# First trip of the software-pipelined image and frequency loops written out through a shared `pairs` helper

A Trainium2 kernel in raw Bass, reviewed for correctness before it was run.

## The reference

~~~python
import numpy as np
import jax
import jax.numpy as jnp
def _softmax(x, axis=-1):
    return jax.nn.softmax(x, axis=axis)
def _gelu(x):
    return jax.nn.gelu(x, approximate=True)
def _silu(x):
    return jax.nn.silu(x)
def _sigmoid(x):
    return jax.nn.sigmoid(x)
def _layernorm(x, axis=-1, eps=1e-5):
    m = jnp.mean(x, axis=axis, keepdims=True)
    v = jnp.var(x, axis=axis, keepdims=True)
    return (x - m) / jnp.sqrt(v + eps)
def _scatter_add(tgt, idx, src, axis=0):
    return tgt.at[idx].add(src)
def _segment_sum(src, seg, n):
    return jax.ops.segment_sum(src, seg, n)
kernel_name = 'mk_conv_preact_d4_conv_nchw64_3fa3f0'
def setup_inputs(seed: int = 0):
    np.random.seed(seed)
    _w = jnp.asarray
    def _rec_inputs():
        import jax
        import jax.numpy as jnp
        _gk = jax.random.key(seed)
        x = -8.268e-05 + 0.9999 * jax.random.normal(jax.random.fold_in(_gk, 1), (32, 64, 112, 112), jnp.float32)
        return x
    x = _rec_inputs()
    def _L0_conv_setup():
        import jax, jax.numpy as jnp
        import numpy as np
        key = jax.random.key(seed)
        k1, k2 = jax.random.split(key)
        x = jax.random.normal(k1, (64, 64, 112, 112), dtype=jnp.float32)
        weight = jax.random.normal(k2, (64, 64, 3, 3), dtype=jnp.float32) * 0.1
        alpha = jnp.ones((64, 1, 1), dtype=jnp.float32)
        return {'x': x, 'weight': weight, 'alpha': alpha}
    _L0_conv_all = _L0_conv_setup()
    _L0_conv_in = {k: v for k, v in _L0_conv_all.items() if k in ('weight', 'alpha', )}
    del _L0_conv_all
    def _L1_conv_setup():
        import jax, jax.numpy as jnp
        import numpy as np
        key = jax.random.key(seed)
        k1, k2 = jax.random.split(key)
        x = jax.random.normal(k1, (8, 64, 256, 512), dtype=jnp.float32)
        weight = jax.random.normal(k2, (64, 64, 64, 64, 2), dtype=jnp.float32) * 0.01
        return {'x': x, 'weight': weight}
    _L1_conv_all = _L1_conv_setup()
    _L1_conv_in = {k: v for k, v in _L1_conv_all.items() if k in ('weight', )}
    del _L1_conv_all
    def _L2_conv_setup():
        import jax, jax.numpy as jnp
        import numpy as np
        PADDING = (3, 3)
        STRIDE = (1, 1)
        key = jax.random.key(seed)
        k1, k2, k3 = jax.random.split(key, 3)
        B, Cin, H, W = (16, 64, 256, 256)
        Cout, kH, kW = (64, 7, 7)
        signal = jax.random.normal(k1, (B, Cin, H, W), dtype=jnp.float32)
        weight = jax.random.normal(k2, (Cout, Cin, kH, kW), dtype=jnp.float32) * 0.02
        bias = jax.random.normal(k3, (Cout,), dtype=jnp.float32) * 0.02
        return {'signal': signal, 'weight': weight, 'bias': bias}
    _L2_conv_all = _L2_conv_setup()
    _L2_conv_in = {k: v for k, v in _L2_conv_all.items() if k in ('weight', 'bias', )}
    del _L2_conv_all
    def _L3_conv_setup():
        import jax, jax.numpy as jnp
        import numpy as np
        WS = 8
        NH = 8
        DIM = 64
        HD = DIM // NH
        FF = 3
        KS = 5
        EPS = 1e-06
        def _norm(t):
            return jnp.sqrt(jnp.sum(t * t, axis=-1, keepdims=True))
        key = jax.random.key(seed)
        ks = jax.random.split(key, 9)
        B, C, H, W = (8, DIM, 256, 256)
        x = jax.random.normal(ks[0], (B, C, H, W), dtype=jnp.float32)
        qkv_w = jax.random.normal(ks[1], (3 * C, C), dtype=jnp.float32) * 0.02
        qkv_b = jax.random.normal(ks[2], (3 * C,), dtype=jnp.float32) * 0.02
        proj_w = jax.random.normal(ks[3], (C, C), dtype=jnp.float32) * 0.02
        proj_b = jax.random.normal(ks[4], (C,), dtype=jnp.float32) * 0.02
        scale = jax.random.normal(ks[5], (1, 1, C), dtype=jnp.float32) * 0.02
        pos_enc = jax.random.normal(ks[6], (1, WS * WS, C), dtype=jnp.float32) * 0.02
        dwc_w = jax.random.normal(ks[7], (HD, 1, KS, KS), dtype=jnp.float32) * 0.02
        dwc_b = jax.random.normal(ks[8], (HD,), dtype=jnp.float32) * 0.02
        return {'x': x, 'qkv_w': qkv_w, 'qkv_b': qkv_b, 'proj_w': proj_w, 'proj_b': proj_b, 'scale': scale, 'pos_enc': pos_enc, 'dwc_w': dwc_w, 'dwc_b': dwc_b}
    _L3_conv_all = _L3_conv_setup()
    _L3_conv_in = {k: v for k, v in _L3_conv_all.items() if k in ('qkv_w', 'qkv_b', 'proj_w', 'proj_b', 'scale', 'pos_enc', 'dwc_w', 'dwc_b', )}
    del _L3_conv_all
    return {
        "x": x,
        "L0_conv_weight": _L0_conv_in["weight"],
        "L0_conv_alpha": _L0_conv_in["alpha"],
        "L1_conv_weight": _L1_conv_in["weight"],
        "L2_conv_weight": _L2_conv_in["weight"],
        "L2_conv_bias": _L2_conv_in["bias"],
        "L3_conv_qkv_w": _L3_conv_in["qkv_w"],
        "L3_conv_qkv_b": _L3_conv_in["qkv_b"],
        "L3_conv_proj_w": _L3_conv_in["proj_w"],
        "L3_conv_proj_b": _L3_conv_in["proj_b"],
        "L3_conv_scale": _L3_conv_in["scale"],
        "L3_conv_pos_enc": _L3_conv_in["pos_enc"],
        "L3_conv_dwc_w": _L3_conv_in["dwc_w"],
        "L3_conv_dwc_b": _L3_conv_in["dwc_b"],
    }
def reference(x, L0_conv_weight, L0_conv_alpha, L1_conv_weight, L2_conv_weight, L2_conv_bias, L3_conv_qkv_w, L3_conv_qkv_b, L3_conv_proj_w, L3_conv_proj_b, L3_conv_scale, L3_conv_pos_enc, L3_conv_dwc_w, L3_conv_dwc_b):
    import jax
    import jax.numpy as jnp
    def _L0_conv_ref(x, weight, alpha):
        import jax, jax.numpy as jnp
        import numpy as np
        x_bin = jnp.sign(x)
        w_tern = jnp.round(jnp.tanh(weight))
        out = jax.lax.conv_general_dilated(x_bin, w_tern, window_strides=(1, 1), padding=((1, 1), (1, 1)), dimension_numbers=('NCHW', 'OIHW', 'NCHW'))
        return out * alpha
    def _L1_conv_ref(x, weight):
        import jax, jax.numpy as jnp
        import numpy as np
        B, C, H, W = x.shape
        O = weight.shape[1]
        x_ft = jnp.fft.rfft2(x, norm='ortho')
        full_w = x_ft.shape[-1]
        mlat = min(weight.shape[2], H // 2)
        mlon = min(weight.shape[3], full_w)
        xt = x_ft[:, :, :mlat, :mlon]
        w = jax.lax.complex(weight[:, :, :mlat, :mlon, 0], weight[:, :, :mlat, :mlon, 1])
        out_ft = jnp.einsum('bchw,cohw->bohw', xt, w)
        out_ft_full = jnp.zeros((B, O, H, full_w), dtype=out_ft.dtype)
        out_ft_full = out_ft_full.at[:, :, :mlat, :mlon].set(out_ft)
        return jnp.fft.irfft2(out_ft_full, s=(H, W), norm='ortho')
    def _L2_conv_ref(signal, weight, bias):
        import jax, jax.numpy as jnp
        import numpy as np
        PADDING = (3, 3)
        STRIDE = (1, 1)
        ph, pw = PADDING
        sh, sw = STRIDE
        kH, kW = (weight.shape[-2], weight.shape[-1])
        sig = jnp.pad(signal, ((0, 0), (0, 0), (ph, ph), (pw, pw)))
        Hp, Wp = (sig.shape[-2], sig.shape[-1])
        X = jnp.fft.rfftn(sig, axes=(-2, -1))
        K = jnp.fft.rfftn(weight, s=(Hp, Wp), axes=(-2, -1))
        Y = jnp.einsum('bchw,ochw->bohw', X, jnp.conj(K))
        y = jnp.fft.irfftn(Y, s=(Hp, Wp), axes=(-2, -1))
        out = y[..., :Hp - kH + 1:sh, :Wp - kW + 1:sw]
        out = out + bias[None, :, None, None]
        return out
    def _L3_conv_ref(x, qkv_w, qkv_b, proj_w, proj_b, scale, pos_enc, dwc_w, dwc_b):
        import jax, jax.numpy as jnp
        import numpy as np
        WS = 8
        NH = 8
        DIM = 64
        HD = DIM // NH
        FF = 3
        KS = 5
        EPS = 1e-06
        def _norm(t):
            return jnp.sqrt(jnp.sum(t * t, axis=-1, keepdims=True))
        B, C, H, W = x.shape
        xw = x.reshape(B, C, H // WS, WS, W // WS, WS)
        xw = xw.transpose(0, 2, 4, 3, 5, 1).reshape(-1, WS * WS, C)
        Bw, N, _ = xw.shape
        qkv = xw @ qkv_w.T + qkv_b
        q, k, v = jnp.split(qkv, 3, axis=-1)
        k = k + pos_enc
        q = jax.nn.relu(q) + EPS
        k = jax.nn.relu(k) + EPS
        sc = jax.nn.softplus(scale)
        q = q / sc
        k = k / sc
        qn, kn = (_norm(q), _norm(k))
        q = q ** FF
        k = k ** FF
        q = q / _norm(q) * qn
        k = k / _norm(k) * kn
        q = q.reshape(Bw, N, NH, HD).transpose(0, 2, 1, 3)
        k = k.reshape(Bw, N, NH, HD).transpose(0, 2, 1, 3)
        v = v.reshape(Bw, N, NH, HD).transpose(0, 2, 1, 3)
        kmean = k.mean(axis=2, keepdims=True)
        z = 1.0 / (jnp.einsum('bhnd,bhmd->bhnm', q, kmean) + EPS)
        s = N ** (-0.5)
        kv = jnp.einsum('bhnd,bhne->bhde', k * s, v * s)
        out = jnp.einsum('bhnd,bhde->bhne', q, kv) * z
        out = out.transpose(0, 2, 1, 3).reshape(Bw, N, C)
        vimg = v.reshape(Bw * NH, WS, WS, HD).transpose(0, 3, 1, 2)
        pad = KS // 2
        dwc = jax.lax.conv_general_dilated(vimg, dwc_w, window_strides=(1, 1), padding=[(pad, pad), (pad, pad)], feature_group_count=HD)
        dwc = dwc + dwc_b[None, :, None, None]
        dwc = dwc.reshape(Bw, C, N).transpose(0, 2, 1)
        out = out + dwc
        out = out @ proj_w.T + proj_b
        xr = out.reshape(B, H // WS, W // WS, WS, WS, C)
        xr = xr.transpose(0, 5, 1, 3, 2, 4).reshape(B, C, H, W)
        return xr
    def _gn(v, G=32, eps=1e-5):
        B_, C_, H_, W_ = v.shape
        g = v.reshape(B_, G, C_ // G, H_, W_)
        m = jnp.mean(g, axis=(2, 3, 4), keepdims=True)
        s = jnp.var(g, axis=(2, 3, 4), keepdims=True)
        return ((g - m) / jnp.sqrt(s + eps)).reshape(v.shape)
    def _ln_c(v, eps=1e-6):
        m = jnp.mean(v, axis=1, keepdims=True)
        s = jnp.var(v, axis=1, keepdims=True)
        return (v - m) / jnp.sqrt(s + eps)
    def _ln_t(v, eps=1e-5):
        m = jnp.mean(v, axis=-1, keepdims=True)
        s = jnp.var(v, axis=-1, keepdims=True)
        return (v - m) / jnp.sqrt(s + eps)
    def _to_tokens(v):
        B_, C_, H_, W_ = v.shape
        return v.reshape(B_, C_, H_ * W_).transpose(0, 2, 1)
    def _from_tokens(t, like):
        B_, C_, H_, W_ = like.shape
        return t.transpose(0, 2, 1).reshape(B_, C_, H_, W_)
    x = x + _L0_conv_ref(_gn(x), L0_conv_weight, L0_conv_alpha)
    x = x + _L1_conv_ref(_gn(x), L1_conv_weight)
    x = x + _L2_conv_ref(_gn(x), L2_conv_weight, L2_conv_bias)
    x = x + _L3_conv_ref(_gn(x), L3_conv_qkv_w, L3_conv_qkv_b, L3_conv_proj_w, L3_conv_proj_b, L3_conv_scale, L3_conv_pos_enc, L3_conv_dwc_w, L3_conv_dwc_b)
    return x
_drawn_inputs = setup_inputs
def setup_inputs(seed=0):
    import zlib
    import numpy as np
    out = dict(_drawn_inputs(seed))
    spreads = {'L0_conv_alpha': (1.0, 0.2)}
    factors = {'L2_conv_bias': 4.422,
     'L3_conv_qkv_w': 8.0,
     'L3_conv_qkv_b': 8.0,
     'L3_conv_proj_w': 8.0,
     'L3_conv_proj_b': 4.39,
     'L3_conv_scale': 8.0,
     'L3_conv_pos_enc': 8.0,
     'L3_conv_dwc_w': 8.0,
     'L3_conv_dwc_b': 8.0}
    for name, (base, spread) in spreads.items():
        noise = np.random.default_rng([zlib.crc32(name.encode()), seed]).standard_normal(out[name].shape)
        drawn = base * np.exp(spread * noise) if base else spread * noise
        out[name] = jnp.asarray(drawn.astype(out[name].dtype))
    for name, factor in factors.items():
        out[name] = (out[name] * factor).astype(out[name].dtype)
    return out
~~~

## The kernel before

This version passed the check below.

Parts that the change does not touch are left out, as marked.

~~~python
from contextlib import ExitStack
import numpy as np
import concourse.bass as bass
from concourse import mybir
ALU = mybir.AluOpType
ACT = mybir.ActivationFunctionType
AX = mybir.AxisListType
F32 = mybir.dt.float32
F16 = mybir.dt.float16
BF16 = mybir.dt.bfloat16
P = 128
C = 64
H = W = 112
J = H // 2
PIX = J * W
KH = H // 2
KW = W // 2 + 1
KP = KH // 2
FR = 2 * KW
FP = 128
ROWS = 4
CHUNKS = J // ROWS
N4 = ROWS * W
BANK = 512
GN_EPS = 1e-5
def wait(eng, sem, value):
    if isinstance(value, int) and value <= 0:
        return
    eng.wait_ge(sem, value)
    if eng.engine in (mybir.EngineType.SP, mybir.EngineType.Pool) and not isinstance(value, int):
        eng.nop(nofuse=True)
def wait_apart(eng, sem, value):
    wait(eng, sem, value)
    if not isinstance(value, int):
        eng.nop(nofuse=True)
class Chain:
    def __init__(self, eng, sem, per, n):
        self.eng, self.sem, self.at = eng, sem, n * per
    def __call__(self, ins):
        ins.then_inc(self.sem, 1)
        self.at = self.at + 1
        self.eng.wait_ge(self.sem, self.at)
def constants():
    k, w = np.arange(KH), np.arange(KW)
    n = np.arange(H)
    ang = 2 * np.pi * np.outer(n, k) / H
    fwd_h = (np.stack([np.cos(ang), -np.sin(ang)], -1).reshape(H, 2 * KH) / H).reshape(J, 2, -1).transpose(1, 0, 2)
    fwd_h = fwd_h.reshape(H, -1)
    aw = 2 * np.pi * np.outer(n, w) / W
    fwd_w = np.concatenate([
        np.stack([np.cos(aw), -np.sin(aw)], -1).reshape(W, FR),
        np.stack([np.sin(aw), np.cos(aw)], -1).reshape(W, FR)], 1)
    inv_h = np.zeros((P, 2, H))
    inv_h[0:KH, 0], inv_h[64:64 + KH, 0] = np.cos(ang).T, -np.sin(ang).T
    inv_h[0:KH, 1], inv_h[64:64 + KH, 1] = np.sin(ang).T, np.cos(ang).T
    inv_w = np.zeros((P, W))
    twice = np.where((w == 0) | (w == W // 2), 1.0, 2.0)[:, None] / W
    inv_w[0:KW], inv_w[64:64 + KW] = np.cos(aw).T * twice, -np.sin(aw).T * twice
    p = np.arange(P)
    group = ((p[:, None] % C) // 2 == (p[None, :] % C) // 2) / 4.0
    head = (p[:, None] // 8 == p[None, :] // 8) / 64.0
    tok = np.arange(P)
    win, y, x = tok // 64, tok % 64 // 8, tok % 8
    taps = np.zeros((P, 25, P))
    for t in range(25):
        ok = ((win[:, None] == win[None, :]) & (y[:, None] == y[None, :] + t // 5 - 2)
              & (x[:, None] == x[None, :] + t % 5 - 2))
        taps[:, t] = ok
    made = dict(fwd_h=fwd_h, fwd_w=fwd_w, inv_h=inv_h.reshape(P, 2 * H), inv_w=inv_w, group=group,
                head=head, ident=np.eye(P), taps=taps.reshape(P, 25 * P))
    return {k: np.ascontiguousarray(v, np.float32) for k, v in made.items()}
def overlapped(eng, images, prep, conv, rest):
    prep(0, 0)
    prep(1, 1)
    conv(0, 0)
    if images > 2:
        with eng.Fori(0, images // 2 - 1) as t:
            for odd in range(2):
                prep(2 * t + (2 + odd), odd)
                conv(2 * t + (1 + odd), 1 - odd)
                rest(2 * t + odd, odd)
    conv(images - 1, 1)
    rest(images - 2, 0)
    rest(images - 1, 1)
def local_conv_and_forward_dft(nc, B, x, weight, alpha, cst, x1, xf):
    with ExitStack() as ctx:
        sb = lambda name, shape, dt=F32: ctx.enter_context(nc.sbuf_tensor("a_" + name, shape, dt))
        sem = lambda name: ctx.enter_context(nc.semaphore("a_" + name))
        ps = ctx.enter_context(nc.psum_tensor("a_ps", [P, 8, BANK], F32))
        xc = sb("xc", [P, 2, J, W])
        x1s = sb("x1s", [P, J, W])
        signs = sb("signs", [P, 2, J + 1, W + 2], BF16)
        xh = sb("xh", [P, C, W])
        yw = sb("yw", [P, 2, KH, C])
        freq = sb("freq", [P, KP, FP])
        wraw = sb("wraw", [C, C, 9])
        wpos = sb("wpos", [C, C, 9])
        wtern = sb("wtern", [C, C, 9])
        wst = sb("wst", [P, 2, 3, 2, C], BF16)
        ident = sb("ident", [P, P])
        group = sb("group", [P, P])
        fh = sb("fh", [H, 2 * KH])
        fw = sb("fw", [W, 2, FR])
        alph = sb("alph", [P, 1])
        bn = sb("bn", [P, CHUNKS, 6])
        mv = sb("mv", [P, 2])
        stx = sb("stx", [P, 2, 2])
        sty = sb("sty", [P, 2, 2])
# ... lines 109 to 122 left out
        conv_done = sem("conv_done")
        x1_done = sem("x1_done")
        x1_out = sem("x1_out")
        x1_stats = sem("x1_stats")
# ... lines 127 to 131 left out
        dft_done = sem("dft_done")
        dft_copied = sem("dft_copied")
        dc_done = sem("dc_done")
        freq_out = sem("freq_out")
        prep_at, conv_at, rest_at = sem("prep_at"), sem("conv_at"), sem("rest_at")
        PREP_LINKS, CONV_LINKS, REST_LINKS = 3, 3, 3
        GROUPS = C // 4 + KP // 4
        block = ctx.enter_context(nc.Block())
        @block.sync
        def _(sp):
            for dst, src in ((wraw[:], weight.rearrange("o c h w -> o c (h w)")), (ident[:], cst["ident"]),
                             (group[:], cst["group"]), (fh[:], cst["fwd_h"]),
                             (fw[:], cst["fwd_w"].rearrange("h (r f) -> h r f", r=2)),
                             (alph[0:C], alpha), (alph[C:P], alpha)):
                sp.dma_start(dst, src).then_inc(cst_in, 16)
            def load(n, odd):
                for hp in range(2):
                    src = x[bass.ds(n, 1)].rearrange("b c (j hp) w -> hp (b c) j w", hp=2)[hp]
                    sp.dma_start(xc[C * hp:C * hp + C, odd], src).then_inc(x_in[odd], 16)
            def turn(n):
                wait(sp, x1_out, 16 * (n + 1))
                wait(sp, dft_done, n * GROUPS)
                for hp in range(2):
                    src = x1[bass.ds(n, 1)].rearrange("b hp c j w -> hp (b j) c w")[hp]
                    sp.dma_start(xh[J * hp:J * hp + J], src).then_inc(xh_in, 16)
            load(0, 0)
            load(1, 1)
            if B > 2:
                with sp.Fori(0, B // 2 - 1) as t:
                    for odd in range(2):
                        wait(sp, x1_done, (2 * t + (odd + 1)) * CHUNKS)
                        load(2 * t + (2 + odd), odd)
                        turn(2 * t + odd)
            turn(B - 2)
            turn(B - 1)
        @block.gpsimd
        def _(pool):
            pool.memset(signs[:], 0.0)
            pool.memset(freq[:], 0.0)
            pool.memset(wst[:], 0.0).then_inc(pads, 1)
            def store_x1(n):
                wait(pool, x1_done, (n + 1) * CHUNKS)
                dst = x1[bass.ds(n, 1)].rearrange("b hp c j w -> (b hp c) j w")
                pool.dma_start(dst, x1s[:]).then_inc(x1_out, 16)
            def store_freq(n):
                wait(pool, dft_copied, (n + 1) * GROUPS)
                wait(pool, dc_done, n + 1)
                dst = xf[:, :, bass.ds(n, 1)].rearrange("k p b f -> p k (b f)")
                pool.dma_start(dst, freq[:]).then_inc(freq_out, 16)
            overlapped(pool, B, lambda n, odd: None, lambda n, odd: store_x1(n), lambda n, odd: store_freq(n))
            pool.wait_ge(x1_out, 16 * B)
            pool.wait_ge(freq_out, 16 * B)
        @block.vector
        def _(dve):
            EDGE = 0.5493061443340549
            dve.wait_ge(cst_in, 16 * 7)
            dve.tensor_scalar(wpos[:], wraw[:], EDGE, None, ALU.is_gt).then_inc(w_tern, 1)
            dve.tensor_scalar(wtern[:], wraw[:], -EDGE, None, ALU.is_lt).then_inc(w_tern, 1)
            dve.wait_ge(w_tern, 2)
            dve.tensor_tensor(wtern[:], wpos[:], wtern[:], ALU.subtract).then_inc(w_tern, 1)
# ... lines 192 to 198 left out
            def moments(st, link):
                dve.nop(nofuse=True)
                link(dve.bn_aggr(mv[:], bn[:]))
                link(dve.tensor_copy(st[:, 0:1], mv[:, 0:1]))
                return dve.scalar_tensor_tensor(st[:, 1:2], mv[:, 0:1], mv[:, 0:1], mv[:, 1:2],
                                                ALU.mult, ALU.add)
            def prep(n, odd):
                link = Chain(dve, prep_at, PREP_LINKS, n)
                wait(dve, x_in[odd], 16 * (n + (2 - odd)))
# ... lines 208 to 210 left out
                moments(stx[:, odd], link).then_inc(x_stats, 1)
            def conv(n, odd):
                link = Chain(dve, conv_at, CONV_LINKS, n)
                wait(dve, x1_out, 16 * n)
                for c in range(CHUNKS):
                    wait(dve, conv_done, n * CHUNKS + (c + 1))
                    dve.scalar_tensor_tensor(
                        x1s[:, ROWS * c:ROWS * c + ROWS].rearrange("p a w -> p (a w)"), ps[:, c % 3, 0:N4],
                        alph[:], xc[:, odd, ROWS * c:ROWS * c + ROWS].rearrange("p a w -> p (a w)"),
                        ALU.mult, ALU.add).then_inc(x1_done, 1)
                wait(dve, x1_done, (n + 1) * CHUNKS)
                for c in range(CHUNKS):
                    ins = dve.bn_stats(bn[:, c], x1s[:, ROWS * c:ROWS * c + ROWS].rearrange("p a w -> p (a w)"))
                link(ins)
                moments(sty[:, odd], link).then_inc(x1_stats, 1)
            def rest(n, odd):
                link = Chain(dve, rest_at, REST_LINKS, n)
                wait(dve, x1_group, n + 1)
# ... lines 229 to 239 left out
                dve.tensor_tensor(freq[0:C, 0, 0:1], freq[0:C, 0, 0:1], dc[0:C], ALU.add).then_inc(dc_done, 1)
            overlapped(dve, B, prep, conv, rest)
        @block.scalar
        def _(act):
            act.wait_ge(pads, 1)
            def prep(n, odd):
                wait(act, x_mean, n + 1)
                act.activation(negm[:, odd:odd + 1], ps[:, 3, 0:1], ACT.Copy, scale=-1.0).then_inc(neg_mean, 1)
# ... lines 248 to 251 left out
                act.activation(signs[0:C, odd, 1:J + 1, 1:W + 1], xc[C:P, odd], ACT.Sign,
                               bias=negm[C:P, odd:odd + 1]).then_inc(signed, 1)
            def rest(n, odd):
                wait(act, x1_var, n + 1)
                act.activation(rstd[:], gst[:, 3:4], ACT.Sqrt).then_inc(x1_std, 1)
# ... lines 257 to 270 left out
        def _(pe):
# ... lines 272 to 276 left out
            pe.wait_ge(w_put, 6)
            def prep(n, odd):
                wait(pe, x_stats, n + 1)
                wait(pe, neg_mean, n)
                pe.matmul(ps[:, 3, 0:2], group[:], stx[:, odd], start=True, stop=True,
                          skip_group_check=True).then_inc(x_mean, 1)
            def conv(n, odd):
                wait(pe, signed, 2 * (n + 1))
                for c in range(CHUNKS):
                    wait(pe, x1_done, n * CHUNKS + max(c - 2, 0))
                    for t in range(6):
                        pr, kx = divmod(t, 3)
# ... lines 289 to 291 left out
                    ins.then_inc(conv_done, 1)
            def rest(n, odd):
                wait(pe, x1_stats, n + 1)
                wait(pe, x1_var, n)
                pe.matmul(ps[:, 7, 0:2], group[:], sty[:, odd], start=True, stop=True,
                          skip_group_check=True).then_inc(x1_group, 1)
                wait(pe, xh_in, 32 * (n + 1))
                for g in range(C // 4):
                    wait(pe, dft_copied, n * GROUPS + max(g - 2, 0))
                    for c in range(4):
                        ins = pe.matmul(ps[0:W, 4 + g % 3, H * c:H * c + H], xh[0:H, 4 * g + c], fh[:],
                                        start=(c == 0), stop=(c == 3), skip_group_check=True)
                    ins.then_inc(dft_done, 1)
                for g in range(KP // 4):
                    wait(pe, dft_copied, n * GROUPS + (C // 4 if g == 0 else C // 4 + g - 2))
                    for k in range(4 * g, 4 * g + 4):
                        for r in range(2):
                            ins = pe.matmul(ps[:, 4 + (C // 4 + g) % 3, FR * (k % 4):FR * (k % 4) + FR],
                                            yw[0:W, r, 2 * k:2 * k + 2].rearrange("w k c -> w (k c)"), fw[:, r],
                                            start=(k % 4 == 0 and r == 0), stop=(k % 4 == 3 and r == 1),
                                            skip_group_check=True)
                    ins.then_inc(dft_done, 1)
            overlapped(pe, B, prep, conv, rest)
def mix_frequencies(nc, B, weight, xf, yf):
    with ExitStack() as ctx:
        sb = lambda name, shape, dt=F32: ctx.enter_context(nc.sbuf_tensor("b_" + name, shape, dt))
        sem = lambda name: ctx.enter_context(nc.semaphore("b_" + name))
        ps = ctx.enter_context(nc.psum_tensor("b_ps", [P, 8, BANK], F32))
# ... lines 320 to 329 left out
        PER = min(BANK // (2 * B), 8)
        GROUPS = -(-KW // PER)
        block = ctx.enter_context(nc.Block())
        @block.sync
        def _(sp):
            def load(k, odd):
                for half in range(2):
                    wait(sp, mixed[half], (k - 1) * GROUPS)
                src = weight.rearrange("c o (k two) w r -> two k c o w r", two=2)
                for half in range(2):
                    sp.dma_start(wt[C * half:C * half + C, odd],
                                 src[half, bass.ds(k, 1)].rearrange("k c o w r -> (k c) o (w r)")
                                 ).then_inc(loaded[odd], 16)
                sp.dma_start(xs[:, odd], xf[bass.ds(k, 1)].rearrange("k p b f -> (k p) (b f)")).then_inc(loaded[odd], 16)
            load(0, 0)
            load(1, 1)
            with sp.Fori(0, KP // 2 - 1) as t:
                for odd in range(2):
                    load(2 * t + (2 + odd), odd)
        @block.gpsimd
        def _(pool):
            pool.memset(ys[:], 0.0).then_inc(padded, 1)
            def turn(k, odd):
                wait(pool, loaded[odd], 24 * (k + (2 - odd)))
                for half in range(2):
                    wait_apart(pool, mixed[half], (k - 1) * GROUPS)
                pool.tensor_scalar(xj[:, odd, :, 0:KW, 0], xs[:, odd, :, 0:KW, 1], -1.0, None, ALU.mult).then_inc(turned, 1)
                pool.tensor_copy(xj[:, odd, :, 0:KW, 1], xs[:, odd, :, 0:KW, 0]).then_inc(turned, 1)
            def store(k, odd):
                for half in range(2):
                    wait(pool, copied[half], (k + 1) * GROUPS)
                pool.dma_start(yf[bass.ds(k, 1)].rearrange("k p b f -> (k p) (b f)"), ys[:, odd]
                               ).then_inc(stored[odd], 16)
            turn(0, 0)
            with pool.Fori(0, KP // 2 - 1) as t:
                for odd in range(2):
                    turn(2 * t + (1 + odd), 1 - odd)
                    store(2 * t + odd, odd)
            turn(KP - 1, 1)
            store(KP - 2, 0)
            store(KP - 1, 1)
            for odd in range(2):
                pool.wait_ge(stored[odd], 16 * (KP // 2))
        def take(eng, copy, half):
            def body(k, odd):
                wait(eng, stored[odd], 8 * (k - odd))
                for g in range(GROUPS):
                    lo, hi = g * PER, min(g * PER + PER, KW)
                    wait(eng, mixed[half], k * GROUPS + (g + 1))
                    copy(ys[C * half:C * half + C, odd, :, lo:hi].rearrange("p b w r -> p w b r"),
                         ps[C * half:C * half + C, 4 * half + g % 4, 0:2 * B * (hi - lo)].rearrange(
                             "p (w b r) -> p w b r", b=B, r=2)).then_inc(copied[half], 1)
            eng.wait_ge(padded, 1)
            body(0, 0)
            body(1, 1)
            with eng.Fori(1, KP // 2) as t:
                for odd in range(2):
                    body(2 * t + odd, odd)
        @block.scalar
        def _(act):
            take(act, lambda o, i: act.activation(o, i, ACT.Copy), 0)
        @block.vector
        def _(dve):
            take(dve, lambda o, i: dve.tensor_copy(o, i), 1)
        @block.tensor
        def _(pe):
            def body(k, odd):
                wait(pe, loaded[odd], 24 * (k + (2 - odd)))
                wait(pe, turned, 2 * (k + 1))
                for g in range(GROUPS):
                    lo, hi = g * PER, min(g * PER + PER, KW)
                    for half in range(2):
                        rows = slice(C * half, C * half + C)
                        wait_apart(pe, copied[half], k * GROUPS + (g - 3))
                        for f in range(lo, hi):
                            at = 2 * B * (f - lo)
                            for r, src in ((0, xs), (1, xj)):
                                ins = pe.matmul(ps[rows, 4 * half + g % 4, at:at + 2 * B], wt[rows, odd, :, f, r],
                                                src[rows, odd, :, f], start=(f == lo and r == 0),
                                                stop=(f == hi - 1 and r == 1), skip_group_check=True)
                        ins.then_inc(mixed[half], 1)
            body(0, 0)
            body(1, 1)
            with pe.Fori(1, KP // 2) as t:
                for odd in range(2):
                    body(2 * t + odd, odd)
WS = 8
TOK = WS * WS
A7 = H // (2 * WS)
Q7 = W // (2 * WS)
QTOK = Q7 * 2 * TOK
CONV_MMS = 28 * 3
NCH = 15
EPS = 1e-6
def prepare_weights(nc, args, cst, to):
    with ExitStack() as ctx:
        sb = lambda name, shape, dt=F32: ctx.enter_context(nc.sbuf_tensor("w_" + name, shape, dt))
        sem = lambda name: ctx.enter_context(nc.semaphore("w_" + name))
        ps = ctx.enter_context(nc.psum_tensor("w_ps", [P, 8, BANK], F32))
# ... lines 429 to 446 left out
        LOADS = [
# ... lines 448 to 464 left out
        @block.sync
        def _(sp):
            for dst, src in LOADS:
                if len(src.shape) == 1:
                    src = src.rearrange("(c i) -> c i", i=1)
                sp.dma_start(dst, src).then_inc(loaded, 16)
        @block.gpsimd
        def _(pool):
# ... lines 473 to 483 left out
        def _(pe):
# ... lines 485 to 495 left out
            pe.matmul(ps[:, 7, 0:1], to["wproj"][:].rearrange("p r c -> p (r c)"), sbias[:],
                      start=True, stop=True).then_inc(bias_sum, 1)
        @block.vector
        def _(dve):
            link = Chain(dve, dve_at, 0, 0)
            dve.wait_ge(loaded, 16 * len(LOADS))
            link(dve.tensor_reduce(top[:], conv_w[:].rearrange("p c t -> p (c t)"), AX.X, ALU.max,
                                   apply_absolute_value=True))
            link(dve.tensor_scalar(top[:], top[:], 1e-30, None, ALU.max))
            link(dve.reciprocal(up[:], top[:]))
# ... lines 506 to 518 left out
            dve.wait_ge(cleared, 1)
            for r in range(2):
                rows = slice(C * r, C * r + C)
                for k in range(2):
                    dve.tensor_tensor(to["wqkv"][rows, k, r], ps[0:C, 7, C * k:C * k + C], inv_sc[0:C], ALU.mult)
                dve.tensor_copy(to["wqkv"][rows, 2, r], ps[0:C, 7, P:P + C])
                ins = dve.tensor_copy(to["wproj"][rows, r], ps[0:C, 7, P + C:2 * P])
            ins.then_inc(put, 1)
            for ky in range(7):
                dve.wait_ge(turned, ky + 2)
                for q in range(2):
                    pr, rp = divmod(ky + q, 2)
                    got = ps[0:C, ky, 0:7 * C].rearrange("c (k o) -> c k o", k=7)
                    high = to["wst"][C * rp:C * rp + C, 0, pr, :, q]
                    link(dve.tensor_copy(high, got))
                    dve.tensor_tensor(to["wst"][C * rp:C * rp + C, 1, pr, :, q], got, high, ALU.subtract)
            for t in range(25):
                for d in range(WS):
                    if t == 0:
                        ins = dve.tensor_scalar(to["spread"][:, d], taps[:, t], stencil[:, d, t:t + 1], None, ALU.mult)
                    else:
                        ins = dve.scalar_tensor_tensor(to["spread"][:, d], taps[:, t], stencil[:, d, t:t + 1],
                                                       to["spread"][:, d], ALU.mult, ALU.add)
                link(ins)
            dve.wait_ge(bias_sum, 1)
            dve.tensor_tensor(to["pbias"][:], ps[:, 7, 0:1], pb[:], ALU.add)
def image_steps(eng, images, bring, both, last):
    bring(0, 0)
    both(0, 0, False)
    if images > 2:
        with eng.Fori(0, images // 2 - 1) as t:
            for odd in range(2):
                bring(2 * t + (1 + odd), 1 - odd)
                both(2 * t + (1 + odd), 1 - odd, True)
    bring(images - 1, 1)
    both(images - 1, 1, True)
    last(images, 0)
def large_conv_and_attention(nc, B, args, cst, x1, yf, out):
    with ExitStack() as keep:
        sb = lambda name, shape, dt=F32: keep.enter_context(nc.sbuf_tensor("c_" + name, shape, dt))
        ident = sb("ident", [P, P])
        group = sb("group", [P, P])
        head = sb("head", [P, P])
        inv_h = sb("inv_h", [P, 2, H])
        inv_w = sb("inv_w", [P, W])
        wst = sb("wst", [P, 2, 4, 7, 2, C], F16)
        unscale = sb("unscale", [P, 1])
        cbias = sb("cbias", [P, 1])
        wqkv = sb("wqkv", [P, 3, 2, C])
        wproj = sb("wproj", [P, 2, C])
        bqk = sb("bqk", [P, 2, 2, C])
        bv = sb("bv", [P, 2 * C])
        epsc = sb("epsc", [P, 4, C])
        spread = sb("spread", [P, WS, P])
        pbias = sb("pbias", [P, 1])
        prepare_weights(nc, args, cst, dict(
            ident=ident, group=group, head=head, inv_h=inv_h, inv_w=inv_w, wst=wst, unscale=unscale,
            cbias=cbias, wqkv=wqkv, wproj=wproj, bqk=bqk, bv=bv, epsc=epsc, spread=spread, pbias=pbias))
        sem = lambda name: keep.enter_context(nc.semaphore("c_" + name))
        ps = keep.enter_context(nc.psum_tensor("c_ps", [P, 8, BANK], F32))
        xr = sb("xr", [P, 2, J, W])
# ... lines 580 to 608 left out
        names = """ys_in zeros c1_done c1_taken c2_done x2_done bn_at stats_done grouped var_done std_done
            rstd_done normed hi_done lo_done conv_done conv_taken x3_done xn_done qkv_done qk_taken u_done u2_done
            s2_done u3_done u6_done s6_done ratio_at ratio_done f_done scaled dwc_done dw_taken qt_done qt_taken
            kv_done kvm_done km_done qs_done num_done den_done den_taken ones x2_stats dwt_done inv_done mul_done att_done
            proj_done o2_done xo_done out_done bn3_done""".split()
        s = type("Semaphores", (), {n: sem(n) for n in names})
        block = keep.enter_context(nc.Block())
        spans = [(1 + ROWS * k, min(1 + ROWS * (k + 1), J + 2)) for k in range(NCH)]
        @block.sync
        def _(sp):
            def load_ys(n):
                wait(sp, s.c1_done, 16 * n)
                src = yf[:, :, bass.ds(n, 1)].rearrange("k (kp o) b f -> (k kp) o (b f)", kp=2)
                sp.dma_start(ys[0:KH], src).then_inc(s.ys_in, 16)
                sp.dma_start(ys[64:64 + KH, :, 0:FP - 1], src[:, :, 1:FP]).then_inc(s.ys_in, 16)
            def load_x1(n, odd):
                sp.dma_start(xr[:, odd], x1[bass.ds(n, 1)].rearrange("b hp c j w -> (b hp c) j w")
                             ).then_inc(x1_in[odd], 16)
            def store(n, odd):
                for a in range(A7):
                    wait(sp, s.xo_done, n * A7 + (a + 1))
                    for hp in range(2):
                        dst = out[bass.ds(n, 1), :, 16 * a:16 * a + 16].rearrange(
                            "b c (j hp) w -> hp (b c) j w", hp=2)[hp]
                        sp.dma_start(dst, xr[C * hp:C * hp + C, odd, 8 * a:8 * a + 8]).then_inc(s.out_done, 16)
            sp.wait_ge(s.zeros, 1)
            load_ys(0)
            load_x1(0, 0)
            load_ys(1)
            load_x1(1, 1)
            if B > 2:
                with sp.Fori(0, B // 2 - 1) as t:
                    for odd in range(2):
                        load_ys(2 * t + (2 + odd))
                        store(2 * t + odd, odd)
                        wait(sp, s.out_done, (2 * t + (1 + odd)) * (A7 * 32))
                        load_x1(2 * t + (2 + odd), odd)
            store(B - 2, 0)
            store(B - 1, 1)
            sp.wait_ge(s.out_done, B * A7 * 32)
        @block.tensor
        def _(pe):
            at = [0]
            pe.wait_ge(s.ones, 1)
            def conv_some(n, upto):
                while at[0] < upto:
                    c, i = divmod(at[0], CONV_MMS)
                    t, part = divmod(i, 3)
                    pr, kx = divmod(t, 7)
                    if i == 0:
                        wait(pe, s.lo_done, n * NCH + min(c + 2, NCH))
                        wait(pe, s.conv_taken, n * CHUNKS + (c - 1))
                    ws, xs = ((0, 0), (0, 1), (1, 0))[part]
                    ins = pe.matmul(ps[:, c % 2, 0:N4], wst[:, ws, pr, kx].rearrange("p q o -> p (q o)"),
                                    xp[:, xs, ROWS * c + pr:ROWS * c + pr + ROWS, kx:kx + W],
                                    start=(i == 0), stop=(i == CONV_MMS - 1))
                    if i == CONV_MMS - 1:
                        ins.then_inc(s.conv_done, 1)
                    at[0] += 1
            def stats(count):
                wait(pe, s.stats_done, count + 1)
                wait(pe, s.rstd_done, count)
                pe.matmul(ps[:, 7, 0:2], group[:], st[:], start=True, stop=True).then_inc(s.grouped, 1)
            def bring(n, odd):
                wait(pe, s.ys_in, 32 * (n + 1))
                wait(pe, s.o2_done, (n - 1) * A7)
                for g in range(16):
                    if g >= 5:
                        wait_apart(pe, s.c1_taken, n * 16 + (g - 4))
                    for o in range(4 * g, 4 * g + 4):
                        for r in range(2):
                            ins = pe.matmul(ps[64 * r:64 * r + 64, 2 + g % 5, H * (o % 4):H * (o % 4) + H],
                                            ys[0:120, o, 0:FP:2], inv_h[0:120, r],
                                            start=(o % 4 == 0), stop=(o % 4 == 3), skip_group_check=True)
                    ins.then_inc(s.c1_done, 1)
                if not isinstance(n, int) or n:
                    stats(2 * n - 1)
                wait(pe, s.c1_taken, n * 16 + 16)
                for g in range(CHUNKS):
                    wait(pe, s.x2_done, n * CHUNKS + max(g - 4, 0))
                    for j in range(4 * g, 4 * g + 4):
                        ins = pe.matmul(ps[:, 2 + g % 5, W * (j % 4):W * (j % 4) + W],
                                        z[:, 2 * j:2 * j + 2].rearrange("p h c -> p (h c)"), inv_w[:],
                                        start=(j % 4 == 0), stop=(j % 4 == 3), skip_group_check=True)
                    ins.then_inc(s.c2_done, 1)
                stats(2 * n)
            def attend(l, a, conv):
                wait(pe, s.xn_done, l + 1)
                wait(pe, s.o2_done, l)
                for q in range(Q7):
                    if q == 6:
                        wait(pe, s.qk_taken, 3 * l + 1)
                    ins = pe.matmul(ps[:, 2 + q % 6, 0:6 * C], xn[:, 2 * q:2 * q + 2].rearrange("p w t -> p (w t)"),
                                    wqkv[:].rearrange("p k r c -> p (k r c)"), start=True, stop=True)
                    if q in (3, 5, 6):
                        ins.then_inc(s.qkv_done, 1)
                conv(10)
                wait(pe, s.qk_taken, 3 * l + 3)
                for d in range(WS):
                    ins = pe.matmul(ps[:, 3 + d // 4, 112 * (d % 4):112 * (d % 4) + 112], spread[:, d],
                                    v[:, :, 0:2 * C].rearrange("p q (r h d) -> p q r h d", r=2, d=WS)[:, :, :, :, d],
                                    start=(d % 4 == 0), stop=(d % 4 == 3), skip_group_check=True)
                ins.then_inc(s.dwc_done, 1)
                conv(100)
                wait(pe, s.scaled, l + 1)
                for q in range(Q7):
                    ins = pe.transpose(ps[:, 5 + q // 4, P * (q % 4):P * (q % 4) + P], cube[:, q, 0].rearrange("p r c -> p (r c)"), ident[:])
                ins.then_inc(s.qt_done, 1)
                conv(105)
                for w in range(2):
                    if w == 0:
# ... lines 720 to 723 left out
                    for q in range(Q7):
                        ins = pe.matmul(ps[:, 2 + 3 * w + q // 3, 129 * (q % 3):129 * (q % 3) + 129],
                                        cube[rows, q, 1].rearrange("p r c -> p (r c)"), v[rows, q, 0:129],
                                        start=(q % 3 == 0), stop=(q % 3 == 2 or q == 6), skip_group_check=True)
                    ins.then_inc(s.kv_done, 1)
                conv(120)
# ... lines 730 to 753 left out
                conv(2 * CONV_MMS)
            def both(n, odd, attention):
                at[0] = 0
                if attention:
# ... lines 758 to 770 left out
        def _(act):
            def deviation(count):
                wait(act, s.var_done, count + 1)
                act.activation(gst[:, 3:4], gst[:, 3:4], ACT.Sqrt).then_inc(s.std_done, 1)
            def bring(n, odd):
                wait(act, s.conv_done, n * CHUNKS)
                for g in range(16):
# ... lines 778 to 798 left out
            def take_conv(n, c):
                wait(act, s.conv_done, n * CHUNKS + (c + 1))
                wait(act, s.x3_done, n * CHUNKS + (c - 1))
                act.activation(cv[:, c % 2], ps[:, c % 2, 0:N4], ACT.Identity, scale=unscale[:], bias=cbias[:]
                               ).then_inc(s.conv_taken, 1)
            def attend(l, a, odd, conv):
                wait(act, s.qkv_done, 3 * l)
                for wr in range(2):
# ... lines 807 to 847 left out
                ins.then_inc(s.o2_done, 1)
            def both(n, odd, attention):
                if attention:
                    for a in range(A7):
# ... lines 852 to 863 left out
        def _(dve):
            dve.wait_ge(s.ones, 1)
            def norm(which, count, bn):
# ... lines 867 to 879 left out
                dve.scalar_tensor_tensor(nrm[:, which, 1:2], gst[:, 0:1], -1.0, nrm[:, which, 0:1],
                                         ALU.mult, ALU.mult).then_inc(s.rstd_done, 1)
            def bring(n, odd):
                if not isinstance(n, int) or n:
                    wait(dve, s.xn_done, (n - 1) * A7)
                    wait(dve, s.bn3_done, n * CHUNKS)
                    norm(1, 2 * n - 1, bn3)
# ... lines 887 to 903 left out
            def x3_stats(n, odd, c):
                wait(dve, s.x3_done, n * CHUNKS + (c + 1))
                dve.bn_stats(bn3[:, c], xr[:, odd, ROWS * c:ROWS * c + ROWS].rearrange("p a w -> p (a w)")
                             ).then_inc(s.bn3_done, 1)
            def attend(l, a, conv):
                conv(-1)
                wait(dve, s.u3_done, l)
# ... lines 911 to 962 left out
                dve.tensor_tensor(flat[:, BANK:QTOK], ps[:, 7, 0:QTOK - BANK], flat[:, BANK:QTOK], ALU.add
                                  ).then_inc(s.att_done, 1)
            def both(n, odd, attention):
                if attention:
                    for a in range(A7):
# ... lines 968 to 972 left out
            def last(n, odd):
                wait(dve, s.bn3_done, n * CHUNKS)
                wait(dve, s.xn_done, (n - 1) * A7)
                norm(1, 2 * n - 1, bn3)
                for a in range(A7):
# ... lines 978 to 980 left out
        def _(pool):
            pool.memset(ys[:], 0.0).then_inc(s.zeros, 1)
            pool.memset(v[:], 1.0).then_inc(s.ones, 1)
            def bring(n, odd):
                wait_apart(pool, s.c2_done, (n + 1) * CHUNKS)
                for lo, hi in ((0, 1), (58, 59)):
# ... lines 987 to 992 left out
            def add_conv(n, odd, c):
                wait(pool, s.conv_taken, n * CHUNKS + (c + 1))
                here = xr[:, odd, ROWS * c:ROWS * c + ROWS].rearrange("p a w -> p (a w)")
                pool.tensor_tensor(here, cv[:, c % 2], here, ALU.add).then_inc(s.x3_done, 1)
            def attend(l, a, odd, conv):
                conv(-1)
                wait(pool, s.u2_done, l + 1)
# ... lines 1000 to 1011 left out
                pool.tensor_tensor(here, o2[:], here, ALU.add).then_inc(s.xo_done, 1)
            def both(n, odd, attention):
                if attention:
                    for a in range(A7):
# ... lines 1016 to 1024 left out
def build(nc, a, cst, x1, xf, yf, out):
    B = a["x"].shape[0]
# ... lines 1027 to 1030 left out
def kernel(**inputs):
# ... lines 1032 to 1038 left out
    for name, a in inputs.items():
        arrays[f"in_{name}"] = a = _np.ascontiguousarray(a)
        args[name] = nc.dram_tensor(f"in_{name}", a.shape, f32, kind="ExternalInput").ap()
    for name, a in constants().items():
        arrays[f"cst_{name}"] = a
        cst[name] = nc.dram_tensor(f"cst_{name}", a.shape, f32, kind="ExternalInput").ap()
    B = inputs["x"].shape[0]
    x1 = nc.dram_tensor("x1", (B, 2, C, J, W), f32, kind="Internal").ap()
    xf = nc.dram_tensor("xf", (KP, P, B, FP), f32, kind="Internal").ap()
    yf = nc.dram_tensor("yf", (KP, P, B, FP), f32, kind="Internal").ap()
    out = nc.dram_tensor("out", (B, C, H, W), f32, kind="ExternalOutput").ap()
# ... lines 1050 to 1052 left out
~~~

## The change

The loops that walk images or frequency rows two at a time started at trip 0, where many waits computed in registers come out as zero. A helper `pairs` now emits trip 0 as straight code with Python integers and runs the hardware loop from trip 1. Waits that need nothing drop out at build time, and every register wait in these loops has a positive target. The helper serves `overlapped`, `image_steps`, both image loops on the sync engine, and the Pool loop in `mix_frequencies`.

~~~diff
--- before.py
+++ after.py
@@ -68,18 +68,24 @@
         taps[:, t] = ok
     made = dict(fwd_h=fwd_h, fwd_w=fwd_w, inv_h=inv_h.reshape(P, 2 * H), inv_w=inv_w, group=group,
                 head=head, ident=np.eye(P), taps=taps.reshape(P, 25 * P))
     return {k: np.ascontiguousarray(v, np.float32) for k, v in made.items()}
+def pairs(eng, images, step):
+    if images > 2:
+        step(0)
+    if images > 4:
+        with eng.Fori(1, images // 2 - 1) as t:
+            step(t)
 def overlapped(eng, images, prep, conv, rest):
+    def step(t):
+        for odd in range(2):
+            prep(2 * t + (2 + odd), odd)
+            conv(2 * t + (1 + odd), 1 - odd)
+            rest(2 * t + odd, odd)
     prep(0, 0)
     prep(1, 1)
     conv(0, 0)
-    if images > 2:
-        with eng.Fori(0, images // 2 - 1) as t:
-            for odd in range(2):
-                prep(2 * t + (2 + odd), odd)
-                conv(2 * t + (1 + odd), 1 - odd)
-                rest(2 * t + odd, odd)
+    pairs(eng, images, step)
     conv(images - 1, 1)
     rest(images - 2, 0)
     rest(images - 1, 1)
 def local_conv_and_forward_dft(nc, B, x, weight, alpha, cst, x1, xf):
@@ -155,14 +161,14 @@
                     src = x1[bass.ds(n, 1)].rearrange("b hp c j w -> hp (b j) c w")[hp]
                     sp.dma_start(xh[J * hp:J * hp + J], src).then_inc(xh_in, 16)
             load(0, 0)
             load(1, 1)
-            if B > 2:
-                with sp.Fori(0, B // 2 - 1) as t:
-                    for odd in range(2):
-                        wait(sp, x1_done, (2 * t + (odd + 1)) * CHUNKS)
-                        load(2 * t + (2 + odd), odd)
-                        turn(2 * t + odd)
+            def step(t):
+                for odd in range(2):
+                    wait(sp, x1_done, (2 * t + (odd + 1)) * CHUNKS)
+                    load(2 * t + (2 + odd), odd)
+                    turn(2 * t + odd)
+            pairs(sp, B, step)
             turn(B - 2)
             turn(B - 1)
         @block.gpsimd
         def _(pool):
@@ -359,13 +365,14 @@
                 for half in range(2):
                     wait(pool, copied[half], (k + 1) * GROUPS)
                 pool.dma_start(yf[bass.ds(k, 1)].rearrange("k p b f -> (k p) (b f)"), ys[:, odd]
                                ).then_inc(stored[odd], 16)
-            turn(0, 0)
-            with pool.Fori(0, KP // 2 - 1) as t:
+            def step(t):
                 for odd in range(2):
                     turn(2 * t + (1 + odd), 1 - odd)
                     store(2 * t + odd, odd)
+            turn(0, 0)
+            pairs(pool, KP, step)
             turn(KP - 1, 1)
             store(KP - 2, 0)
             store(KP - 1, 1)
             for odd in range(2):
@@ -542,15 +549,15 @@
                 link(ins)
             dve.wait_ge(bias_sum, 1)
             dve.tensor_tensor(to["pbias"][:], ps[:, 7, 0:1], pb[:], ALU.add)
 def image_steps(eng, images, bring, both, last):
+    def step(t):
+        for odd in range(2):
+            bring(2 * t + (1 + odd), 1 - odd)
+            both(2 * t + (1 + odd), 1 - odd, True)
     bring(0, 0)
     both(0, 0, False)
-    if images > 2:
-        with eng.Fori(0, images // 2 - 1) as t:
-            for odd in range(2):
-                bring(2 * t + (1 + odd), 1 - odd)
-                both(2 * t + (1 + odd), 1 - odd, True)
+    pairs(eng, images, step)
     bring(images - 1, 1)
     both(images - 1, 1, True)
     last(images, 0)
 def large_conv_and_attention(nc, B, args, cst, x1, yf, out):
@@ -635,15 +642,15 @@
             load_ys(0)
             load_x1(0, 0)
             load_ys(1)
             load_x1(1, 1)
-            if B > 2:
-                with sp.Fori(0, B // 2 - 1) as t:
-                    for odd in range(2):
-                        load_ys(2 * t + (2 + odd))
-                        store(2 * t + odd, odd)
-                        wait(sp, s.out_done, (2 * t + (1 + odd)) * (A7 * 32))
-                        load_x1(2 * t + (2 + odd), odd)
+            def step(t):
+                for odd in range(2):
+                    load_ys(2 * t + (2 + odd))
+                    store(2 * t + odd, odd)
+                    wait(sp, s.out_done, (2 * t + (1 + odd)) * (A7 * 32))
+                    load_x1(2 * t + (2 + odd), odd)
+            pairs(sp, B, step)
             store(B - 2, 0)
             store(B - 1, 1)
             sp.wait_ge(s.out_done, B * A7 * 32)
         @block.tensor
~~~

## The check

The check is the build for the chip, then a run in the instruction-level simulator with its race detector on. The run must end, and the outputs must be finite and agree with the reference within bounds. The ways it can end:

A. it passes
B. a data race: two accesses to the same memory (SBUF, PSUM or DRAM) that nothing orders, a PSUM bank conflict among them
C. a semaphore race: a wait that different increments can meet, or an increment or clear that is not ordered with a wait and can change what the wait sees
D. deadlock or hang: instructions wait on each other for ever, whether the build finds the cycle, the simulator stops, or the run times out
E. NaN or inf turns up in an output or on the way
F. wrong values: finite, but they differ from the reference by more than the check allows
G. a read of memory that was never written or still holds another tile's data, or an access out of bounds
H. the build refuses the kernel: no space, an operand or instruction that the hardware rules do not allow, or a check of the builder such as low-precision accumulation
I. the chip stops the program with an error

## The review, before the run

**Trip counts.** The old loop was `Fori(0, images // 2 - 1)`. For B = 32 that is t = 0..14. The new form runs `step(0)` and then `eng.Fori(1, images // 2 - 1)`, which is t = 1..14, so there are again 15 trips. For `pairs(pool, KP, step)` with KP = 28, the old loop covered 0..12 and the new one covers 0 and 1..12. With 4 images `step(0)` runs alone, and with 2 images nothing runs. Each `step` body keeps the old statement order.

**Engines against each other.** In phases one and three, every engine goes through the same helper or an equivalent sequence. In `mix_frequencies` only Pool is changed; sync, PE and the two copying engines keep their loops. Their counts are absolute in `k`, so the split point on one engine does not matter to the others. Pool's `step(0)` does turn 1, store 0, turn 2, store 1.
- Turn 1 waits `loaded[1]` at 24·2 = 48, which is three DMAs.
- Turn 2 waits `loaded[0]` at 24·4 = 96 and `mixed` at GROUPS = 8. Sync's `load(2, 0)` needs only `mixed` ≥ 8 from k = 0, so there is no cycle.

**Waits that vanish.** `wait` returns early for an integer ≤ 0. The new cases include `wait(sp, dft_done, n * GROUPS)` at n = 0, `wait_apart(pool, mixed[half], (k - 1) * GROUPS)` at k = 1, and `wait(pe, s.o2_done, l)` at l = 0. All of these were waits for ≥ 0 before, so no ordering is lost.

**Missing nops.** Integer waits emit no `eng.nop(nofuse=True)` on SP and Pool, nor in `wait_apart`. The nop is tied to register targets. Integer forms of the same routines already ran in the passing version: `turn(B - 2)`, `turn(KP - 1, 1)`, `store_freq` at the last images, and `both(images - 1, 1, True)`.

**Integer special cases.** `if not isinstance(n, int) or n:` skips only n = 0. The written-out `bring(1, 1)` and `bring(2, 0)` still run `stats(2 * n - 1)` and `norm`, with counts 1 and 3. `at[0] = 0` is reset inside `both`, so the static convolution cursor restarts for each image. `Chain` gets `n * per` as an integer, and its links only add one.

**Input buffers.** `xc[:, odd]` is reloaded for image 2 only after `x1_done` ≥ 14, so the last convolution read is done. `x_in[0]` then reaches 64, matching 16·(2 + 2). The two half-image DMAs share a semaphore, but the target covers both in full. That satisfies the rule in the Trainium skill's "DMA: Bandwidth & Descriptors" that only the full count proves the data landed.

**`xh`, `ys` and `xr`.** `turn(1)` waits `dft_done` ≥ 23 before overwriting `xh`. `load_ys(2)` waits `c1_done` ≥ 32, both first-stage passes. `load_x1(2, 0)` waits `out_done` ≥ 224, which is 14 stores of 16.

**PSUM.** Bank choices depend on static indices such as `c`, `g` and `q`, never on the trip. In `conv(1)` bank `c % 3` is guarded by `x1_done` ≥ 14 + max(c − 2, 0). Chunk 0 therefore starts after all 14 chunks of image 0 are drained. No collision is introduced.

**Same-engine sequences.** The newly static joins include `conv(0)` to `prep(2)` and `both(0)` to `bring(1)`. On DVE, `mv` and `bn` are reused across the first join just as between `prep(0, 0)` and `prep(1, 1)`, which were already static. The join does not rely on loop entry for ordering.

**Shapes, numerics and build.** `bass.ds(n, 1)` with an integer was already used for the first and last images. `Fori(1, …)` is already used by `take`. Arithmetic and operands are unchanged, and no on-chip buffer is added. Code grows by two images in phases one and three, and by two frequency rows on Pool in `mix_frequencies`.

**Least trusted place.** The written-out attention trip `both(1, 1, True)` deserves the least trust, because l = 0 now meets integer code in parts not shown. The visible waits, such as `3 * l`, `l + 1` and `3 * l + 3`, are plain arithmetic and stay valid.

Chances: A 94%, B 1.5%, C 1%, D 1.5%, E 0.3%, F 0.5%, G 0.2%, H 0.8%, I 0.2%.

Forecast: A.

## The result

The version passed the check.

## Which parts matter

Each of these was run through the same check:

- the change without its part at lines 159 to 164 (from `if B > 2:`) of the kernel before: passed the check
- the change without its part at lines 546 to 645 (from `bring(0, 0)`) of the kernel before: passed the check

## Why

**What the change does.** Trip 0 of each loop becomes straight code with `step(0)`, and the hardware loop starts at trip 1. It should neither lose nor repeat a trip, nor carry state wrongly from one emission of the body to the next.

**Trip counts.** At the reference's batch of 32 the old loop ran t = 0..14. Now `step(0)` runs, and then `eng.Fori(1, images // 2 - 1)` runs t = 1..14. On Pool in `mix_frequencies`, KP = 28 gives 0, then 1..12, where it was 0..12. A loop left at `Fori(0, …)` after `step(0)` would have repeated trip 0. The repeated stores and loads would then push semaphores ahead of the image numbers (not run).

**Engines against each other.** Wait targets are absolute in the image or row number, as in `wait(sp, x1_done, (2 * t + (odd + 1)) * CHUNKS)`. An engine that splits its loop therefore agrees with one that does not.
- The run without the part at lines 159 to 164 shows this for sync in phase one. There sync kept its loop from 0 while the other phase-one engines, which go through `overlapped`, had trip 0 written out. It passed.
- `mix_frequencies` shows the same in the change itself: only Pool's loop is newly split there, sync still starts at trip 0, and the other engines already had their first rows written out.

**Dropped waits.** `wait` returns early on `value <= 0`. At trip 0 this removes `wait(sp, dft_done, n * GROUPS)` at n = 0 and `(k - 1) * GROUPS` at k = 1. A wait for zero orders nothing. The waits that matter stay positive: `turn(1)` still needs `dft_done` ≥ 23 before `xh` is overwritten, and `turn(2, 0)` needs `loaded[0]` ≥ 96 and `mixed` ≥ 8.

**State kept while the code is emitted.** `step` is now traced twice, so Python state must start afresh each time.
- On the tensor engine `both` sets `at[0] = 0`. Without that line, the `while at[0] < upto` loop would emit no convolution matmuls for the next image (not run).
- `Chain` is rebuilt in each call from `n * per`, which works for an integer or a register.

**Integer special cases.** `if not isinstance(n, int) or n:` skips only image 0. Had the test been `not isinstance(n, int)` alone, images 1 and 2, like the last image, would have lost `stats(2 * n - 1)`, and the later waits on counts would probably have hung (not run).

**New joins.** On the vector engine `prep(2)` now follows `conv(0)` in straight code. `bn` is safe because `link(dve.bn_aggr(mv[:], bn[:]))` waits before anything rewrites it. `mv` is rewritten only after `link(ins)` has waited for the last `bn_stats`, which was issued after the last read of `mv`, exactly as between `prep(0, 0)` and `prep(1, 1)`, which passed before.

**What is not settled.** The run without the part at lines 546 to 645 put phase three back in its old form and also passed. Neither reverted part is therefore needed to pass this check. No run shows a gain in speed. Batches of 2 and 4, where the guards `images > 2` and `images > 4` act, were not run.

## On a chip

By the Trainium skill's page on PSUM, two engines meeting in one bank and quadrant at the same time raise an error on the chip. In the printed code the waits that guard the banks keep every positive target, so no new exposure from dropped waits is seen there. Nothing shown settles whether the chip needs the `eng.nop(nofuse=True)` that integer waits leave out, or whether the longer code runs faster.

## The review in hindsight

The forecast was right. The deciding step was the statement that counts "are absolute in `k`, so the split point on one engine does not matter to the others". The run with sync's phase-one part left out agrees with it for that split in phase one.

The review also worked out the targets that matter: 48, 96 and 8 on Pool, 23 for `xh`, 64 for `x_in[0]`. It noticed that the integer forms of the same routines had already run at the ends of the loops.

One step was thin. "The join does not rely on loop entry for ordering" was argued by likeness to `prep(0, 0)` and `prep(1, 1)`. The code allows a direct argument for `bn`: the `Chain` wait after `bn_aggr`. For `mv` it is the `Chain` wait on the last `bn_stats`, before `bn_aggr` rewrites it.

## What to carry to other kernels

When the first trip of a hardware loop is written out, count the trips on both sides of the split and confirm that wait targets are absolute in the item number. In this kernel, whose targets are absolute, the run with one engine left unsplit still passed the check. Check every branch that asks whether the index is an integer, and every Python cursor that must be reset each time the body is emitted.
